# A change to a kernel

A Trainium2 kernel in raw Bass. Each change is traced through the code before it is run; then its result is given, and at the end why.

## The inputs

From the reference program:

~~~python
kernel_name = 'mk_seq_postln_d1_jaxref_r4_af8b33'
~~~

The reference program's inputs, by name, type and shape:

~~~text
L0_attn_x: float32 [8, 1024, 256]
L0_attn_Wq1: float32 [256, 256]
L0_attn_Wq2: float32 [256, 256]
L0_attn_Wk1: float32 [256, 256]
L0_attn_Wk2: float32 [256, 256]
L0_attn_Wv: float32 [512, 256]
L0_attn_Wc: float32 [256, 512]
L0_attn_gn_w: float32 [32]
L0_attn_gn_b: float32 [32]
L0_attn_gamma: float32 [32]
L0_attn_lq1: float32 [16, 1, 1]
L0_attn_lk1: float32 [16, 1, 1]
L0_attn_lq2: float32 [16, 1, 1]
L0_attn_lk2: float32 [16, 1, 1]
L0_ffn_wqkv: float32 [2, 256, 1536]
L0_ffn_q_scale: float32 [2, 64]
L0_ffn_k_scale: float32 [2, 64]
L0_ffn_wo: float32 [2, 512, 256]
L0_ffn_ln_g: float32 [2, 256]
L0_ffn_ln_b: float32 [2, 256]
L0_ffn_w1: float32 [2, 256, 1364]
L0_ffn_b1: float32 [2, 1364]
L0_ffn_w2: float32 [2, 682, 256]
L0_ffn_b2: float32 [2, 256]
~~~

## The kernel

This version passes the check below. Parts that the changes do not touch are left out, as marked.

~~~python
import math
from contextlib import ExitStack
import concourse.bass as bass
from concourse import mybir
F32 = mybir.dt.float32
BF16 = mybir.dt.bfloat16
ALU = mybir.AluOpType
ACT = mybir.ActivationFunctionType
AX_X = mybir.AxisListType.X
P = 128
EPS = 1e-5
NEG = -3.0e38
START = 64
HEADS = 16
# ... lines 15 to 24 left out
LHEADS = 8
LD = 64
WIN = 8
HID = 682
HB = 6
HP = -(-HID // HB)
NORM_SHIFT = 10
def done(n):
    return n + START
def sent(n):
    return 16 * n + START
# ... lines 36 to 44 left out
    for half in range(2):
# ... lines 46 to 50 left out
SLOTS = 2 * len(PIECES) + 1
BESIDE = (4, 4, 3, 3, 3, 2, 2, 3)
T_AT = 6
AHEAD = 2 * SLOTS - 1
def slot_of(k):
    return k + (k >= T_AT)
# ... lines 57 to 62 stand in the diff
        def sb(name, shape, dt):
            n = 2 if dt == BF16 else 4
            for x in shape[1:]:
                n *= x
            at = (top[0] + 31) // 32 * 32
            top[0] = at + n
            return nc.alloc_sbuf_tensor_at(name, shape, dt, offset=at)
        def sem(name):
            s = ctx.enter_context(nc.semaphore(name))
            counters.append(s)
            return s
        counters = []
        ps = ctx.enter_context(nc.psum_tensor("ps", [P, 8, 512], F32))
# ... lines 76 to 81 left out
        identf = sb("identf", [P, P], F32)
# ... lines 83 to 118 left out
        window = sb("window", [P, 2, 256], F32)
# ... lines 120 to 123 left out
        tabc = sb("tabc", [P, WIN, 4, LD], F32)
        tab = sb("tab", [P, WIN, 4, LD], F32)
        scl = sb("scl", [P, 4, LD], F32)
        lnp = sb("lnp", [P, 2, 2], F32)
        b1 = sb("b1", [HP, 2, HB], F32)
# ... lines 129 to 140 stand in the diff
        sm = sb("sm", [P, 2, 2, 256], F32)
        mxw = sb("mxw", [P, 4, 2], F32)
        sumw = sb("sumw", [P, 4, 2], F32)
        ptw = sb("ptw", [P, 2, 4, P], F32)
        ot = sb("ot", [P, 4, 1024], F32)
# ... lines 146 to 201 left out
        k2_ready = sem("k2_ready")
        tab_done = sem("tab_done")
        xin_ready = sem("xin_ready")
        xs_ready = sem("xs_ready")
        xw_ready = sem("xw_ready")
        qk_full = sem("qk_full")
        v_full = sem("v_full")
        vt_done = sem("vt_done")
        sqw_done = sem("sqw_done")
        ssq_done = sem("ssq_done")
# ... lines 212 to 217 stand in the diff
        rot_done = sem("rot_done")
        tq_full = sem("tq_full")
        tq_read = sem("tq_read")
        s_full = sem("s_full")
# ... lines 222 to 225 left out
        t_full = sem("t_full")
        t_read = sem("t_read")
        o_full = sem("o_full")
        o_read = sem("o_read")
        wo_full = sem("wo_full")
        xm_done = sem("xm_done")
# ... lines 232 to 251 left out
        pool_passed = sem("pool_passed")
# ... lines 253 to 256 left out
        def _(sp):
# ... lines 258 to 263 left out
            with sp.Fori(0, nb) as b:
# ... lines 265 to 274 left out
                def max_rows(h):
                    slot = SLOTS - 1 if h == 0 else AHEAD + (h - 1) * SLOTS + (T_AT if h < HEADS - 1 else 0)
# ... lines 277 to 304 left out
            with sp.Fori(0, LAYERS) as l:
# ... lines 306 to 313 left out
                def load(b):
                    lb = l * nb + b
                    sp.wait_ge(xs_ready, done(lb))
                    sp.dma_start(xin[:], d["sx"][bass.ds(lb, 1)].rearrange("a c p t -> p (a c) t")).then_inc(xin_ready, 16)
                def store(b):
                    lb = l * nb + b
# ... lines 320 to 339 left out
        def _(pe):
# ... lines 341 to 343 left out
            def feature_norm(k, src, ready):
                for half in range(2):
                    ready(half)
                    for c in range(2):
                        mmi = pe.matmul(ps[:, 4 + half, :], mean_w[:], src[:, c, half * 512:half * 512 + 512],
                                        start=c == 0, stop=c == 1)
                    mmi.then_inc(mean_full, 1)
                for half in range(2):
                    pe.wait_ge(sq_done, done(k * 2 + half + 1))
                    for c in range(2):
                        mmi = pe.matmul(ps[:, 6 + half, :], mean_w[:], sq[:, c, :], start=c == 0, stop=c == 1)
                    mmi.then_inc(var_full, 1)
            with pe.Fori(0, nb) as b:
# ... lines 357 to 359 left out
                for s in range(QKV_SLOTS):
# ... lines 361 to 367 left out
                    for kc in range(2):
                        if 8 <= s < 16:
                            blk = s - 8
                            mmi = pe.matmul(ps[:, s % 4, :], xt[:, kc, blk * P:(blk + 1) * P], wv[:, kc, :],
                                            start=kc == 0, stop=kc == 1)
                        else:
                            c, n, half = k // 8, k % 8 // 2, k % 2
                            mmi = pe.matmul(ps[:, s % 4, :], wqk[:, kc, n, c, :], xt[:, kc, half * 512:half * 512 + 512],
# ... lines 376 to 390 left out
                def scores(g, u, kb, i):
                    if kb == 0 and i == 0:
                        pe.wait_ge(mrow_ready, sent(2 * g + 2))
                    pe.wait_ge(exp_done, done(g * 16 + 2 * kb + i - 1))
                    for half, lo, hi in halves(kb):
                        mmi = pe.matmul(ps[:, 2 * i + half, lo - half * 512:hi - half * 512],
                                        kt[0:KALL, u, i, kb * P:(kb + 1) * P], qt[0:KALL, u, i, lo:hi],
                                        start=True, stop=True)
                    mmi.then_inc(st_full, 1)
                def values(g, u, kb, n):
                    half, lo, hi = halves(kb)[n]
                    if kb == 0:
                        pe.wait_ge(ev_done, done(g * 2 + (half - 1)))
                    if n == 0:
                        if kb == 0:
                            pe.wait_ge(vs_ready, done(g + 1))
                        pe.wait_ge(masked, done(g * 8 + kb + 1))
                    for q in range(4):
                        i = q % 2
                        w = vs[:, u % 2, kb, i, :] if q < 2 else ones[:]
                        mmi = pe.matmul(ps[32 * q:32 * q + 32, 4 + half, lo - half * 512:hi - half * 512], w,
                                        pt[:, kb % 2, i, lo:hi], start=kb == 0, stop=kb == 4 * half + 3)
                    if n == len(halves(kb)) - 1:
                        mmi.then_inc(pv_done, 1)
                def group(g0, slots, last):
                    for u in range(UNROLL):
# ... lines 417 to 420 left out
                        slot, parity, k = slots + u * SLOTS, 1 + u, 0
                        for kb in range(8):
# ... lines 423 to 425 left out
                            elif one:
                                steps = [(scores, (nxt, un, 0, 0)), (scores, (nxt, un, 0, 1))] + steps
                            if one and not two and kb == 1:
                                max_transpose(nxt, slot, parity)
                            for n, (step, args) in enumerate(steps):
                                step(*args)
                                while two and k < sum(BESIDE[:kb]) + BESIDE[kb] * (n + 1) // len(steps):
                                    if k == T_AT:
                                        max_transpose(nxt, slot + k, parity + k)
                                    piece(g + 2, (u + 2) % UNROLL, k, slot + slot_of(k), parity + slot_of(k))
# ... lines 436 to 442 left out
                scores(h0, 0, 0, 0)
                scores(h0, 0, 0, 1)
                with pe.Fori(0, HEADS // UNROLL - 1) as j:
# ... lines 446 to 449 left out
                for n, (oc, half) in enumerate([(0, 0), (1, 0), (0, 1), (1, 1)]):
                    if n == 0:
                        pe.wait_ge(yn_done, done(b * 4 + 4))
                    for f in range(4):
                        mmi = pe.matmul(ps[:, n, :], wc[:, f, oc * P:(oc + 1) * P], ya[:, f, half * 512:half * 512 + 512],
                                        start=f == 0, stop=f == 3)
# ... lines 456 to 462 stand in the diff
                    lb = pe.snap(l * nb + b)
                    def project(par, n):
                        for kc in range(2):
                            mmi = pe.matmul(ps[:, n, :], xw[:, par, kc, :], wqkv[:, kc, n * 512:n * 512 + 512],
                                            start=kc == 0, stop=kc == 1)
                        return mmi
# ... lines 469 to 548 stand in the diff
                            pe.wait_ge(tq_read, done(W0 + WIN))
                        for f in range(4):
                            mmi = pe.matmul(ps[:, n, :], wo[:, f, oc * P:(oc + 1) * P], ot[:, f, half * 512:half * 512 + 512],
                                            start=f == 0, stop=f == 3)
                        mmi.then_inc(wo_full, 1)
                    for half in range(2):
# ... lines 555 to 561 stand in the diff
                        pe.wait_ge(fs_done, done(lb * 2 + half + 1))
                        for kc in range(2):
                            mmi = pe.matmul(ps[:, 6 + half, :], mean_w[:], sqf[:, kc, :], start=kc == 0, stop=kc == 1)
                        mmi.then_inc(fv_full, 1)
                    for half in range(2):
                        pe.wait_ge(hn_done, done(lb * 4 + 2 * half + 2))
                        for j in range(HB):
                            k = half * HB + j
                            for a, (full, free) in enumerate(((a_full, hh_done), (g_full, ge_done))):
                                if k >= 2:
                                    pe.wait_ge(free, done(lb * 12 + k - 1))
                                for kc in range(2):
                                    mmi = pe.matmul(ps[0:HP, 2 * a + k % 2, :], w1[:, kc, a, j, :],
                                                    cn[:, kc, half * 512:half * 512 + 512], start=kc == 0, stop=kc == 1)
                                mmi.then_inc(full, 1)
                    for half in range(2):
                        pe.wait_ge(hh_done, done(lb * 12 + (half + 1) * HB))
                        for oc in range(2):
                            for j in range(HB):
                                mmi = pe.matmul(ps[:, 4 + 2 * half + oc, :], w2[:, j, oc * P:(oc + 1) * P], hh[:, half, j, :],
                                                start=j == 0, stop=j == HB - 1)
                            mmi.then_inc(w2_full, 1)
                    pe.wait_ge(xo_done, done(lb * 4 + 4))
            with pe.Fori(0, nb) as b:
                feature_norm(b + nb, zc, lambda half: pe.wait_ge(zsum_done, done(b + 1)))
        @block.scalar
        def _(act):
            act.wait_ge(w_ready, sent(N_W))
# ... lines 590 to 603 left out
            with act.Fori(0, nb) as b:
# ... lines 605 to 624 left out
                def exps(g, kb):
                    for i in range(2):
                        act.wait_ge(st_full, done(g * 16 + 2 * kb + i + 1))
                        if i == 0:
                            act.wait_ge(pv_done, done(g * 8 + kb - 1))
                        act.activation(pt[:, kb % 2, i, kb * P:1024],
                                       ps[:, 2 * i:2 * i + 2, :].rearrange("p a q -> p (a q)")[:, kb * P:1024],
                                       ACT.Exp, scale=SCALE).then_inc(exp_done, 1)
                def copy_out(g, half):
# ... lines 634 to 636 left out
                    act.activation(ev[:, half * 512:half * 512 + 512], ps[:, 4 + half, :], ACT.Copy).then_inc(ev_done, 1)
                def invert(g):
                    act.wait_ge(ev_done, done(g * 2 + 2))
                    act.activation(rb[:, :], ev[64:128, :], ACT.Ln).then_inc(ln_done, 1)
                    act.wait_ge(ln_done, done(g + 1))
                    act.activation(rb[:, :], rb[:, :], ACT.Exp, scale=-1.0).then_inc(rb_done, 1)
                def group(g0, first, last):
                    for u in range(UNROLL):
                        g = g0 + u
                        for kb in range(8):
                            exps(g, kb)
# ... lines 648 to 654 left out
                with act.Fori(1, HEADS // UNROLL) as j:
                    group(act.snap(b * HEADS + j * UNROLL), False, False)
                g = act.snap(b * HEADS + HEADS - 1)
                copy_out(g, 1)
                invert(g)
                act.wait_ge(bnag_done, done(b * 4 + 4))
                act.activation(gl[:, :], mv[:, :, 1], ACT.Ln, bias=eps_c[:, 0:1]).then_inc(gl_done, 1)
# ... lines 662 to 734 stand in the diff
                            act.wait_ge(fv_full, done(lb * 2 + half))
                        act.activation(sqf[:, :, :], cn[:, :, half * 512:half * 512 + 512], ACT.Square).then_inc(fs_done, 1)
                        act.wait_ge(fv_full, done(lb * 2 + half + 1))
                        if half:
                            act.wait_ge(fn_done, done(lb * 2 + half))
                        act.activation(rlf[:, :], ps[:, 6 + half, :], ACT.Ln, bias=eps_c[:, 0:1]).then_inc(fl_done, 1)
                        act.wait_ge(fl_done, done(lb * 2 + half + 1))
                        act.activation(rlf[:, :], rlf[:, :], ACT.Exp, scale=-0.5).then_inc(fr_done, 1)
                        act.wait_ge(fn_done, done(lb * 2 + half + 1))
                        for kc in range(2):
                            act.activation(cn[:, kc, half * 512:half * 512 + 512], cn[:, kc, half * 512:half * 512 + 512],
                                           ACT.Identity, scale=lnp[:, 0, kc:kc + 1], bias=lnp[:, 1, kc:kc + 1]).then_inc(hn_done, 1)
                    for k in range(2 * HB):
# ... lines 748 to 753 stand in the diff
        def _(dve):
            dve.memset(mc[:, :, :, :], NEG).then_inc(const_ready, 1)
            dve.memset(kt[96:128, :, :, :], -1.0).then_inc(const_ready, 1)
            dve.wait_ge(w_ready, sent(N_W))
            dve.tensor_copy(ident_b[:], identf[:]).then_inc(ident_ready, 1)
            dve.tensor_tensor(lam_t[:, :, :], lam_in[:, 0:2, :], lam_in[:, 2:4, :], ALU.mult).then_inc(lam_ready, 1)
            dve.wait_ge(lam_ready, done(2))
            dve.tensor_scalar(lam_t[:, :, :], lam_t[:, :, :], 1.0, None, ALU.add).then_inc(lam_ready, 1)
# ... lines 762 to 766 left out
            dve.tensor_scalar(nlam[:, :, :], lam_t[:, 0, :].unsqueeze(2).broadcast_to([P, HEADS, VC]),
                              -LAMBDA_INIT, None, ALU.add).then_inc(lam_ready, 1)
            dve.tensor_tensor(gsc[:, :], gnp[:, 0:2], gnp[:, 2:3].broadcast_to([P, 2]), ALU.mult).then_inc(lam_ready, 1)
            dve.wait_ge(lam_ready, done(7))
            dve.tensor_scalar(gsc[:, :], gsc[:, :], 1.0 - LAMBDA_INIT, None, ALU.mult).then_inc(lam_ready, 1)
            dve.wait_ge(lam_ready, done(8))
            dve.wait_ge(const_ready, done(8))
            def feature_norm(k, src):
                for half in range(2):
                    zh = src[:, :, half * 512:half * 512 + 512]
                    dve.wait_ge(mean_full, done(k * 2 + half + 1))
                    dve.tensor_tensor(zh, zh, ps[:, 4 + half, :].unsqueeze(1).broadcast_to([P, 2, 512]),
# ... lines 779 to 784 left out
            with dve.Fori(0, nb) as b:
# ... lines 786 to 820 left out
                def normalise(g, u):
                    dve.wait_ge(rb_done, done(g + 1))
                    dve.wait_ge(y_ready[u % 2], sent(g - u % 2))
                    dve.tensor_tensor(wy[:, u % 2, :], ev[0:64, :], rb[:, :], ALU.mult).then_inc(wy_done, 1)
# ... lines 825 to 832 left out
                def heads(g0, slots, first, last):
                    for u in range(UNROLL):
                        g = g0 + u
                        slot, parity = slots + u * SLOTS, 1 + u
# ... lines 837 to 854 left out
                normalise(g0 + UNROLL - 1, 1)
                for p in range(2):
                    dve.wait_ge(y_ready[p], sent((b + 1) * HEADS))
                for j in range(4):
                    dve.tensor_tensor(ya[:, j, :], ya[:, j, :], yb[:, j, :], ALU.add).then_inc(ysum_done, 1)
# ... lines 860 to 863 left out
                    dve.sem_inc(dve_passed, 1)
                    dve.bn_aggr(mv[:, j, :], bs[:, j, :, :].rearrange("p a s -> p (a s)")).then_inc(bnag_done, 1)
                dve.wait_ge(gr_done, done(b + 1))
                dve.tensor_scalar(ga[:, :], gl[:, :], gsc[:, 0:1], None, ALU.mult).then_inc(ga_done, 1)
                dve.wait_ge(ga_done, done(b + 1))
                dve.tensor_tensor(gb[:, :], mv[:, :, 0], ga[:, :], ALU.mult).then_inc(gt_done, 1)
                dve.wait_ge(gt_done, done(b + 1))
                dve.tensor_scalar(gb[:, :], gb[:, :], -1.0, gsc[:, 1:2], ALU.mult, ALU.add).then_inc(gb_done, 1)
                dve.wait_ge(gb_done, done(b + 1))
                for j in range(4):
                    dve.tensor_scalar(ya[:, j, :], ya[:, j, :], ga[:, j:j + 1], gb[:, j:j + 1],
                                      ALU.mult, ALU.add).then_inc(yn_done, 1)
                for n, (oc, half) in enumerate([(0, 0), (1, 0), (0, 1), (1, 1)]):
                    dve.wait_ge(out_full, done(b * 4 + n + 1))
                    dve.tensor_tensor(z[:, oc, half * 512:half * 512 + 512], ps[:, n, :],
                                      xt[:, oc, half * 512:half * 512 + 512], ALU.add).then_inc(z_done, 1)
# ... lines 880 to 886 stand in the diff
                dve.wait_ge(tab_done, done(l + 1))
                dve.sem_inc(dve_passed, 1)
# ... lines 889 to 975 stand in the diff
                        dve.wait_ge(fr_done, done(lb * 2 + half + 1))
                        dve.tensor_tensor(ch, ch, rlf[:, :].unsqueeze(1).broadcast_to([P, 2, 512]), ALU.mult).then_inc(fn_done, 1)
                    for k in range(2 * HB):
                        dve.wait_ge(a_full, done(lb * 12 + k + 1))
                        dve.wait_ge(ge_done, done(lb * 12 + k + 1))
                        dve.scalar_tensor_tensor(hh[:, k // HB, k % HB, :], ps[0:HP, k % 2, :], b1[:, 0, k % HB:k % HB + 1],
                                                 ge[:, k % 2, :], ALU.add, ALU.mult).then_inc(hh_done, 1)
                    dve.wait_ge(storedb, sent(lb * 2))
                    for half in range(2):
# ... lines 985 to 991 stand in the diff
                dve.wait_ge(z_ready, sent(b * 2 + 2))
                dve.tensor_tensor(zc[:], zc[:], xin[:], ALU.add).then_inc(zsum_done, 1)
                feature_norm(b + nb, zc)
        @block.gpsimd
        def _(pool):
            for s in counters:
                pool.sem_inc(s, START)
# ... lines 999 to 1004 left out
            pool.affine_select(out=causal[:], in_=causal[:], compare_op=ALU.is_ge, fill=NEG, base=512 - P,
                               pattern=[[-1, 512]], channel_multiplier=1).then_inc(const_ready, 1)
            pool.wait_ge(lam_ready, done(8))
            with pool.Fori(0, nb) as b:
# ... lines 1009 to 1014 left out
                def place_values(g, h, par, i):
                    v = va[:, :, bass.ds(h * VC, VC)]
                    if i == 0:
                        pool.wait_ge(pv_done, done((g - 1) * 8))
                        pool.sem_inc(pool_passed, 1)
                        pool.tensor_copy(vs[:, par, :, 0, :], v)
                    else:
                        pool.tensor_tensor(vs[:, par, :, 1, :], v, nlam[:, bass.ds(h, 1), :].broadcast_to([P, 8, VC]),
                                           ALU.mult).then_inc(vs_ready, 1)
# ... lines 1024 to 1026 left out
                def heads(g0, hh, last):
                    for u in range(UNROLL):
                        g = g0 + u
                        for kb in range(8):
                            pool.wait_ge(exp_done, done(g * 16 + 2 * kb + 2))
                            pool.sem_inc(pool_passed, 1)
# ... lines 1033 to 1035 left out
                            if kb < 2 and not (last and u == UNROLL - 1):
                                place_values(g + 1, hh + u + 1, (u + 1) % 2, kb)
                with pool.Fori(0, HEADS // UNROLL - 1) as j:
                    heads(pool.snap(b * HEADS + j * UNROLL), pool.snap(j * UNROLL), False)
                heads(pool.snap(b * HEADS + HEADS - UNROLL), HEADS - UNROLL, True)
            pool.wait_ge(stored, sent(nb * 2))
# ... lines 1042 to 1048 stand in the diff
                                   pattern=[[-1, P]], channel_multiplier=1)
                i = pool.affine_select(out=prev, in_=prev, compare_op=ALU.is_ge, fill=NEG, base=0,
                                       pattern=[[1, P]], channel_multiplier=-1)
            i.then_inc(k2_ready, 1)
            with pool.Fori(0, LAYERS) as l:
                with pool.Fori(0, nb) as b:
                    W0 = pool.snap((l * nb + b) * WIN)
                    def combine(W):
# ... lines 1057 to 1066 stand in the diff
                        pool.sem_inc(pool_passed, 1)
# ... lines 1068 to 1073 stand in the diff
                    with pool.Fori(0, WIN // 2 - 1) as j:
                        w = pool.snap(j * 2)
                        W = pool.snap(W0 + w)
                        for par in range(2):
                            combine(W + par)
                            tokens(w + (par + 2), W + (par + 2), par)
                    combine(W0 + (WIN - 2))
                    combine(W0 + (WIN - 1))
def rotary_tables(np):
    f = np.float32
    n = WIN * P
    half = np.arange(0, LD, 2, dtype=f)
    inv = f(1.0) / f(10000.0) ** (half / f(LD))
    t = np.arange(n, dtype=f)
    ang = t[:, None] * inv[None, :]
    base = (half + f(0.4 * LD)) / f(1.4 * LD)
    decay = base[None, :].astype(f) ** ((t - n // 2) / f(64.0))[:, None]
    cos, sin = np.cos(ang), np.sin(ang)
    up = f(2.0 ** NORM_SHIFT)
# ... lines 1093 to 1097 left out
    return tab.reshape(WIN, P, 4, LD).transpose(1, 0, 2, 3)
def layouts(inp):
# ... lines 1100 to 1102 left out
    nb = f["attn_x"].shape[0]
# ... lines 1104 to 1110 left out
    out["lam"] = np.broadcast_to(lam, (P, 4, HEADS))
# ... lines 1112 to 1139 left out
    nb = laid["x"].shape[0]
# ... lines 1141 to 1150 left out
~~~

## The check

Each version is built for the chip and then run in the instruction-level simulator with its race detector on. The run must end, and the outputs must be finite and agree with the reference within bounds. A version can fail by a data race, a semaphore race, a deadlock, NaN or inf, wrong values, a read of memory that it has not written, or a refusal by the build. The simulator fills memory that was never written with NaN and refuses most reads of bytes that still belong to an earlier tile.

## Change 1, to the kernel above

~~~diff
--- before.py
+++ after.py
@@ -57,6 +57,10 @@
 def bank_of(slot):
     return 6 + slot % 2
 QKV_SLOTS = 24
+def keys_slot(W, w):
+    return W * 5 if w == 0 else W * 5 - 1
+def probs_slot(W, hp, last):
+    return W * 5 + hp + (2 if hp == 3 and not last else 1)
 def program(nc, d, nb):
     with ExitStack() as ctx:
         top = [nc.sbuf_base]
@@ -129,12 +133,15 @@
         b2 = sb("b2", [P, 2], F32)
         xin = sb("xin", [P, 2, 1024], F32)
         xs = sb("xs", [P, 2, 1025], F32)
+        xm = sb("xm", [P, 2, 1025], F32)
         xw = sb("xw", [P, 2, 2, P], F32)
         sqw = sb("sqw", [P, 1024], F32)
         ra = sb("ra", [P, 2, LHEADS, LD], F32)
         rr = sb("rr", [P, 2, LHEADS, LD], F32)
         rn = sb("rn", [P, 2 * LHEADS], F32)
+        lnn = sb("lnn", [P, 2 * LHEADS], F32)
         rn2 = sb("rn2", [P, 2 * LHEADS], F32)
+        nt = sb("nt", [P, 2 * LHEADS], F32)
         qp = sb("qp", [P, 2, 4, P], F32)
         kp = sb("kp", [P, 4, 2, P], F32)
         vt = sb("vt", [P, 2, 512], F32)
@@ -212,6 +219,7 @@
         ssc_done = sem("ssc_done")
         lnq_done = sem("lnq_done")
         rn_done = sem("rn_done")
+        nt_done = sem("nt_done")
         ra_done = sem("ra_done")
         rr_done = sem("rr_done")
         rsum_done = sem("rsum_done")
@@ -456,7 +464,7 @@
                     mmi.then_inc(out_full, 1)
                 feature_norm(b, z, lambda half: pe.wait_ge(z_done, done(b * 4 + 2 * half + 2)))
             with pe.Fori(0, LAYERS) as l:
-                pe.wait_ge(k2_ready, done(4))
+                pe.wait_ge(k2_ready, done(5))
                 pe.wait_ge(wl_ready, sent((l + 1) * N_L))
                 pe.sem_inc(pe_passed, 1)
                 with pe.Fori(0, nb) as b:
@@ -469,80 +477,92 @@
                     def queries_keys(W, par):
                         pe.wait_ge(xw_ready, done(W + 1))
                         pe.wait_ge(ra_done, done(W * 3))
+                        pe.wait_ge(sqw_done, done(W))
                         project(par, 0)
                         project(par, 1).then_inc(qk_full, 1)
                     def values(W, par):
                         pe.wait_ge(vt_done, done(W))
                         project(par, 2).then_inc(v_full, 1)
-                    def transpose_qk(W, par):
+                    def transpose_qk(W, w):
                         pe.wait_ge(rot_done, done(W + 1))
+                        pe.wait_ge(t_read, done(keys_slot(W, w)))
+                        for hp in range(4):
+                            mmi = pe.transpose(ps[:, 6, hp * P:(hp + 1) * P],
+                                               rr[:, 1, 2 * hp:2 * hp + 2, :].rearrange("p h e -> p (h e)"), identf[:])
+                        mmi.then_inc(t_full, 1)
+                        pe.wait_ge(tq_read, done(W))
                         for hp in range(4):
                             mmi = pe.transpose(ps[:, 3, hp * P:(hp + 1) * P],
                                                rr[:, 0, 2 * hp:2 * hp + 2, :].rearrange("p h e -> p (h e)"), identf[:])
                         mmi.then_inc(tq_full, 1)
-                        pe.wait_ge(t_read, done(W * 5))
-                        for hp in range(4):
-                            mmi = pe.transpose(ps[:, 6, hp * P:(hp + 1) * P],
-                                               rr[:, 1, 2 * hp:2 * hp + 2, :].rearrange("p h e -> p (h e)"), identf[:])
-                        mmi.then_inc(t_full, 1)
-                    def scores(W, par, hp, first):
+                    def scores(W, w, hp):
+                        first = w == 0
                         if hp == 0:
+                            pe.wait_ge(t_read, done(keys_slot(W, w) + 1))
                             pe.wait_ge(tq_read, done(W + 1))
-                            pe.wait_ge(t_read, done(W * 5 + 1))
                         pe.wait_ge(s_read, done(W * 4 + hp - 1))
                         n = P if first else 256
                         for q in range(2):
                             mmi = pe.matmul(ps[:, 4 + hp % 2, q * 256:q * 256 + n], qp[:, q, hp, :],
                                             kp[:, hp, :, :].rearrange("p a k -> p (a k)")[:, 0:n], start=True, stop=True)
                         mmi.then_inc(s_full, 1)
-                    def transpose_p(W, par, hp, first):
+                    def transpose_p(W, w, hp):
+                        slot = probs_slot(W, hp, w == WIN - 1)
                         pe.wait_ge(p_ready, done(W * 4 + hp + 1))
-                        pe.wait_ge(t_read, done(W * 5 + hp + 1))
+                        pe.wait_ge(t_read, done(slot))
                         for q in range(2):
-                            for a in range(1 if first else 2):
+                            for a in range(1 if w == 0 else 2):
                                 mmi = pe.transpose(ps[:, 6, (2 * q + a) * P:(2 * q + a + 1) * P],
                                                    sm[:, hp % 2, q, a * P:(a + 1) * P], identf[:])
                         mmi.then_inc(t_full, 1)
-                    def weigh(W, par, hp, first):
+                    def weigh(W, w, hp):
+                        n = 1 if w == 0 else 2
                         if hp == 0:
                             pe.wait_ge(vt_done, done(W + 1))
                             pe.wait_ge(o_read, done(W))
-                        pe.wait_ge(t_read, done(W * 5 + hp + 2))
-                        for a in range(1 if first else 2):
+                        pe.wait_ge(t_read, done(probs_slot(W, hp, w == WIN - 1) + 1))
+                        for a in range(n):
                             for q in range(2):
                                 mmi = pe.matmul(ps[64 * q:64 * q + 64, 7, hp * P:(hp + 1) * P],
                                                 vt[:, a, (2 * hp + q) * LD:(2 * hp + q + 1) * LD],
-                                                ptw[:, hp % 2, 2 * q + a, :], start=a == 0, stop=first or a == 1)
+                                                ptw[:, hp % 2, 2 * q + a, :], start=a == 0, stop=a == n - 1)
                         mmi.then_inc(o_full, 1)
-                    def attend(W, par, first=False, last=False):
-                        if not last:
-                            queries_keys(W + 1, 1 - par)
-                        scores(W, par, 0, first)
-                        scores(W, par, 1, first)
-                        if not last:
+                    def attend(W, w):
+                        par, more = w % 2, w < WIN - 1
+                        if more:
                             values(W + 1, 1 - par)
-                        transpose_p(W, par, 0, first)
-                        scores(W, par, 2, first)
-                        weigh(W, par, 0, first)
-                        transpose_p(W, par, 1, first)
-                        scores(W, par, 3, first)
-                        weigh(W, par, 1, first)
-                        transpose_p(W, par, 2, first)
-                        weigh(W, par, 2, first)
-                        transpose_p(W, par, 3, first)
-                        weigh(W, par, 3, first)
-                        if not last:
-                            transpose_qk(W + 1, 1 - par)
+                        transpose_p(W, w, 0)
+                        scores(W, w, 2)
+                        weigh(W, w, 0)
+                        if w < WIN - 2:
+                            queries_keys(W + 2, par)
+                        transpose_p(W, w, 1)
+                        scores(W, w, 3)
+                        weigh(W, w, 1)
+                        transpose_p(W, w, 2)
+                        if more:
+                            transpose_qk(W + 1, w + 1)
+                        weigh(W, w, 2)
+                        transpose_p(W, w, 3)
+                        if more:
+                            scores(W + 1, w + 1, 0)
+                        weigh(W, w, 3)
+                        if more:
+                            scores(W + 1, w + 1, 1)
                     W0 = pe.snap(lb * WIN)
                     queries_keys(W0, 0)
                     values(W0, 0)
+                    queries_keys(W0 + 1, 1)
                     transpose_qk(W0, 0)
-                    attend(W0, 0, first=True)
-                    with pe.Fori(0, WIN // 2 - 1) as j:
+                    scores(W0, 0, 0)
+                    scores(W0, 0, 1)
+                    attend(W0, 0)
+                    with pe.Fori(0, 2) as j:
                         W1 = pe.snap(W0 + j * 2 + 1)
                         attend(W1, 1)
-                        attend(W1 + 1, 0)
-                    attend(W0 + (WIN - 1), 1, last=True)
+                        attend(W1 + 1, 2)
+                    for w in (5, 6, 7):
+                        attend(W0 + w, w)
                     for n, (oc, half) in enumerate([(0, 0), (1, 0), (0, 1), (1, 1)]):
                         if n == 0:
                             pe.wait_ge(o_read, done(W0 + WIN))
@@ -555,7 +575,7 @@
                         pe.wait_ge(xm_done, done(lb * 4 + 2 * half + 2))
                         for kc in range(2):
                             mmi = pe.matmul(ps[:, 4 + half, :], mean_w[:],
-                                            xs[:, kc, 1 - kc + half * 512:1 - kc + half * 512 + 512],
+                                            xm[:, kc, 1 - kc + half * 512:1 - kc + half * 512 + 512],
                                             start=kc == 0, stop=kc == 1)
                         mmi.then_inc(fm_full, 1)
                     for half in range(2):
@@ -662,73 +682,79 @@
                 act.wait_ge(gl_done, done(b + 1))
                 act.activation(gl[:, :], gl[:, :], ACT.Exp, scale=-0.5).then_inc(gr_done, 1)
                 feature_norm(b, z)
-            act.preload_act_table_set("natural_log_exp_and_others")
             with act.Fori(0, LAYERS) as l:
                 act.wait_ge(wl_ready, sent((l + 1) * N_L))
-                act.wait_ge(k2_ready, done(4))
+                act.wait_ge(k2_ready, done(5))
                 with act.Fori(0, nb) as b:
+                    act.preload_act_table_set("natural_log_exp_and_others")
                     lb = act.snap(l * nb + b)
                     def squares(W):
                         act.wait_ge(qk_full, done(W + 1))
                         act.activation(sqw[:, :], ps[:, 0:2, :].rearrange("p a q -> p (a q)"), ACT.Square).then_inc(sqw_done, 1)
                     def inverse_norms(W):
                         act.wait_ge(ssc_done, done(W + 1))
-                        act.activation(rn[:, :], rn[:, :], ACT.Ln, scale=float(2 ** (2 * NORM_SHIFT))).then_inc(lnq_done, 1)
+                        act.activation(lnn[:, :], rn[:, :], ACT.Ln).then_inc(lnq_done, 1)
                         act.wait_ge(lnq_done, done(W + 1))
-                        act.activation(rn2[:, :], rn[:, :], ACT.Exp, scale=-0.5).then_inc(rn_done, 1)
+                        act.wait_ge(rot_done, done(W))
+                        act.activation(rn2[:, :], lnn[:, :], ACT.Exp, scale=-0.5).then_inc(rn_done, 1)
                     def values(W, par):
                         act.wait_ge(v_full, done(W + 1))
                         act.wait_ge(o_full, done(W * 4))
                         act.activation(vt[:, par, :], ps[:, 2, :], ACT.Copy).then_inc(vt_done, 1)
-                    def place_qk(W, par):
+                    def place_qk(W, w):
+                        act.wait_ge(t_full, done(keys_slot(W, w) + 1))
+                        act.activation(kp[:, :, w % 2, :], ps[:, 6, :].rearrange("p (a k) -> p a k", a=4), ACT.Copy).then_inc(t_read, 1)
                         act.wait_ge(tq_full, done(W + 1))
                         for q in range(2):
                             rows = slice(64 * q, 64 * q + 64)
                             i = act.activation(qp[rows, q, :, :], ps[rows, 3, :].rearrange("p (a k) -> p a k", a=4), ACT.Copy)
                         i.then_inc(tq_read, 1)
-                        act.wait_ge(t_full, done(W * 5 + 1))
-                        act.activation(kp[:, :, par, :], ps[:, 6, :].rearrange("p (a k) -> p a k", a=4), ACT.Copy).then_inc(t_read, 1)
-                    def exps(W, hp, first):
+                    def exps(W, w, hp):
                         act.wait_ge(s_read, done(W * 4 + hp + 1))
-                        n = P if first else 256
+                        n = P if w == 0 else 256
                         for q in range(2):
                             i = act.activation(sm[:, hp % 2, q, 0:n], sm[:, hp % 2, q, 0:n], ACT.Exp, scale=-1.0,
                                                bias=mxw[:, hp, q:q + 1], accum_out=sumw[:, hp, q:q + 1])
                         i.then_inc(e_done, 1)
-                    def place_p(W, hp, first):
-                        act.wait_ge(t_full, done(W * 5 + hp + 2))
+                    def place_p(W, w, hp):
+                        act.wait_ge(t_full, done(probs_slot(W, hp, w == WIN - 1) + 1))
                         act.wait_ge(o_full, done(W * 4 + hp - 1))
-                        n = 1 if first else 2
+                        n = 1 if w == 0 else 2
                         act.activation(ptw[:, hp % 2, :, :].rearrange("p (q a) k -> p q a k", q=2)[:, :, 0:n, :],
                                        ps[:, 6, :].rearrange("p (q a k) -> p q a k", q=2, a=2)[:, :, 0:n, :],
                                        ACT.Copy).then_inc(t_read, 1)
-                    def attend(W, par, first=False, last=False):
-                        if not last:
-                            squares(W + 1)
-                        exps(W, 0, first)
-                        if not last:
-                            inverse_norms(W + 1)
-                        exps(W, 1, first)
-                        place_p(W, 0, first)
-                        exps(W, 2, first)
-                        place_p(W, 1, first)
-                        exps(W, 3, first)
-                        place_p(W, 2, first)
-                        place_p(W, 3, first)
-                        if not last:
-                            values(W + 1, 1 - par)
-                            place_qk(W + 1, 1 - par)
+                    def attend(W, w):
+                        more = w < WIN - 1
+                        exps(W, w, 0)
+                        exps(W, w, 1)
+                        if more:
+                            values(W + 1, 1 - w % 2)
+                        place_p(W, w, 0)
+                        exps(W, w, 2)
+                        place_p(W, w, 1)
+                        if w < WIN - 2:
+                            squares(W + 2)
+                        exps(W, w, 3)
+                        place_p(W, w, 2)
+                        if more:
+                            place_qk(W + 1, w + 1)
+                        place_p(W, w, 3)
+                        if w < WIN - 2:
+                            inverse_norms(W + 2)
                     W0 = act.snap(lb * WIN)
                     squares(W0)
                     inverse_norms(W0)
                     values(W0, 0)
+                    squares(W0 + 1)
                     place_qk(W0, 0)
-                    attend(W0, 0, first=True)
-                    with act.Fori(0, WIN // 2 - 1) as j:
+                    inverse_norms(W0 + 1)
+                    attend(W0, 0)
+                    with act.Fori(0, 2) as j:
                         W1 = act.snap(W0 + j * 2 + 1)
                         attend(W1, 1)
-                        attend(W1 + 1, 0)
-                    attend(W0 + (WIN - 1), 1, last=True)
+                        attend(W1 + 1, 2)
+                    for w in (5, 6, 7):
+                        attend(W0 + w, w)
                     for half in range(2):
                         act.wait_ge(fc_done, done(lb * 4 + 2 * half + 2))
                         if half:
@@ -748,6 +774,7 @@
                         act.wait_ge(g_full, done(lb * 12 + k + 1))
                         act.wait_ge(hh_done, done(lb * 12 + k - 1))
                         act.activation(ge[:, k % 2, :], ps[0:HP, 2 + k % 2, :], ACT.Gelu, bias=b1[:, 1, k % HB:k % HB + 1]).then_inc(ge_done, 1)
+            act.preload_act_table_set("natural_log_exp_and_others")
             with act.Fori(0, nb) as b:
                 feature_norm(b + nb, zc)
         @block.vector
@@ -880,7 +907,7 @@
                 feature_norm(b, z)
             with dve.Fori(0, LAYERS) as l:
                 dve.wait_ge(wl_ready, sent((l + 1) * N_L))
-                dve.wait_ge(k2_ready, done(4))
+                dve.wait_ge(k2_ready, done(5))
                 dve.tensor_tensor(tab[:, :, :, :].rearrange("p w a e -> p w (a e)"), tabc[:, :, :, :].rearrange("p w a e -> p w (a e)"),
                                   scl[:, :, :].rearrange("p a e -> p (a e)").unsqueeze(1).broadcast_to([P, WIN, 4 * LD]),
                                   ALU.mult).then_inc(tab_done, 1)
@@ -889,87 +916,91 @@
                 with dve.Fori(0, nb) as b:
                     lb = dve.snap(l * nb + b)
                     W0 = dve.snap(lb * WIN)
-                    dve.wait_ge(xin_ready, sent(lb + 1))
-                    dve.tensor_copy(xs[:, :, 1:1025], xin[:, :, :]).then_inc(xs_ready, 1)
                     def norms(W):
                         dve.wait_ge(sqw_done, done(W + 1))
+                        dve.wait_ge(rot_done, done(W))
                         dve.reduce_sum(rn[:, :], sqw[:, :].rearrange("p (h e) -> p h e", e=LD), AX_X).then_inc(ssq_done, 1)
                         dve.wait_ge(ssq_done, done(W + 1))
-                        dve.tensor_scalar(rn[:, :], rn[:, :], 1e-24, None, ALU.max).then_inc(ssc_done, 1)
+                        dve.tensor_scalar(rn[:, :], rn[:, :], 1e-24, float(2 ** (2 * NORM_SHIFT)),
+                                          ALU.max, ALU.mult).then_inc(ssc_done, 1)
                     def rotate(w, W, k):
                         src = ps[:, 0:2, :].rearrange("p a (h e) -> p a h e", e=LD)
                         t = tab[:, bass.ds(w, 1), :, :].rearrange("p w (a s) e -> p (w a) s e", s=2)
                         if k == 0:
                             dve.wait_ge(rsum_done, done(W))
-                            dve.wait_ge(sqw_done, done(W + 1))
+                            dve.wait_ge(qk_full, done(W + 1))
                             dve.tensor_tensor(ra[:, :, :, :], src, t[:, :, 0:1, :].broadcast_to([P, 2, LHEADS, LD]),
                                               ALU.mult).then_inc(ra_done, 1)
                         else:
                             if k == 1:
                                 dve.wait_ge(tq_full, done(W))
-                                dve.wait_ge(t_full, done(W * 5 - 4))
                             lo, frm = (0, 32) if k == 1 else (32, 0)
                             dve.tensor_tensor(rr[:, :, :, lo:lo + 32], src[:, :, :, frm:frm + 32],
                                               t[:, :, 1:2, lo:lo + 32].broadcast_to([P, 2, LHEADS, 32]),
                                               ALU.mult).then_inc(ra_done, 1)
-                    def largest(W, par, hp, first):
+                    def largest(W, w, hp):
                         dve.wait_ge(s_full, done(W * 4 + hp + 1))
-                        dve.wait_ge(t_full, done(W * 5 + hp))
+                        dve.wait_ge(t_full, done(W * 5 + (-1, 1, 2, 3)[hp]))
                         dve.sem_inc(dve_passed, 1)
-                        n = P if first else 256
+                        n = P if w == 0 else 256
                         for q in range(2):
                             i = dve.tensor_tensor_reduce(out=sm[:, hp % 2, q, 0:n], in0=ps[:, 4 + hp % 2, q * 256:q * 256 + n],
-                                                         in1=window[:, par, 0:n], scale=-1.0, scalar=-NEG,
+                                                         in1=window[:, w % 2, 0:n], scale=-1.0, scalar=-NEG,
                                                          op0=ALU.add, op1=ALU.min, accum_out=mxw[:, hp, q:q + 1])
                         i.then_inc(s_read, 1)
-                    def normalise(W, hp, first):
+                    def normalise(W, w, hp):
                         dve.wait_ge(e_done, done(W * 4 + hp + 1))
                         dve.reciprocal(sumw[:, hp, :], sumw[:, hp, :]).then_inc(rc_done, 1)
                         dve.wait_ge(rc_done, done(W * 4 + hp + 1))
-                        n = P if first else 256
+                        n = P if w == 0 else 256
                         for q in range(2):
                             i = dve.tensor_scalar(sm[:, hp % 2, q, 0:n], sm[:, hp % 2, q, 0:n], sumw[:, hp, q:q + 1], None, ALU.mult)
                         i.then_inc(p_ready, 1)
-                    def attend(w, W, par, first=False, last=False):
-                        nx = not last
-                        largest(W, par, 0, first)
-                        if nx:
-                            norms(W + 1)
-                        largest(W, par, 1, first)
-                        if nx:
-                            rotate(w + 1, W + 1, 0)
-                        normalise(W, 0, first)
-                        largest(W, par, 2, first)
-                        if nx:
-                            rotate(w + 1, W + 1, 1)
-                        normalise(W, 1, first)
-                        largest(W, par, 3, first)
-                        if nx:
-                            rotate(w + 1, W + 1, 2)
-                        normalise(W, 2, first)
-                        normalise(W, 3, first)
+                    def attend(W, w, at):
+                        largest(W, w, 1)
+                        normalise(W, w, 0)
+                        normalise(W, w, 1)
+                        largest(W, w, 2)
+                        normalise(W, w, 2)
+                        if w < WIN - 2:
+                            rotate(at + 2, W + 2, 0)
+                        largest(W, w, 3)
+                        if w < WIN - 2:
+                            norms(W + 2)
+                        normalise(W, w, 3)
+                        if w < WIN - 2:
+                            rotate(at + 2, W + 2, 1)
+                            rotate(at + 2, W + 2, 2)
+                        if w < WIN - 1:
+                            largest(W + 1, w + 1, 0)
                         dve.wait_ge(o_full, done(W * 4 + 4))
-                        dve.tensor_copy(ot[:, :, bass.ds(w * P, P)], ps[:, 7, :].rearrange("p (a q) -> p a q", a=4)).then_inc(o_read, 1)
-                    norms(W0)
+                        dve.tensor_copy(ot[:, :, bass.ds(at * P, P)], ps[:, 7, :].rearrange("p (a q) -> p a q", a=4)).then_inc(o_read, 1)
                     for k in range(3):
                         rotate(0, W0, k)
-                    attend(0, W0, 0, first=True)
-                    with dve.Fori(0, WIN // 2 - 1) as j:
+                    norms(W0)
+                    rotate(1, W0 + 1, 0)
+                    norms(W0 + 1)
+                    rotate(1, W0 + 1, 1)
+                    rotate(1, W0 + 1, 2)
+                    largest(W0, 0, 0)
+                    attend(W0, 0, 0)
+                    with dve.Fori(0, 2) as j:
                         odd = dve.snap(j * 2 + 1)
                         W1 = dve.snap(W0 + odd)
-                        attend(odd, W1, 1)
-                        attend(odd + 1, W1 + 1, 0)
-                    attend(WIN - 1, W0 + (WIN - 1), 1, last=True)
+                        attend(W1, 1, odd)
+                        attend(W1 + 1, 2, odd + 1)
+                    for w in (5, 6, 7):
+                        attend(W0 + w, w, w)
                     for n, (oc, half) in enumerate([(0, 0), (1, 0), (0, 1), (1, 1)]):
                         dve.wait_ge(wo_full, done(lb * 4 + n + 1))
                         xh = xs[:, oc, 1 + half * 512:1 + half * 512 + 512]
-                        dve.tensor_tensor(xh, ps[:, n, :], xh, ALU.add).then_inc(xm_done, 1)
+                        dve.tensor_tensor(xm[:, oc, 1 + half * 512:1 + half * 512 + 512], ps[:, n, :], xh, ALU.add).then_inc(xm_done, 1)
                     dve.wait_ge(xm_done, done(lb * 4 + 4))
                     for half in range(2):
                         dve.wait_ge(fm_full, done(lb * 2 + half + 1))
                         for kc in range(2):
                             dve.tensor_tensor(cn[:, kc, half * 512:half * 512 + 512],
-                                              xs[:, kc, 1 - kc + half * 512:1 - kc + half * 512 + 512],
+                                              xm[:, kc, 1 - kc + half * 512:1 - kc + half * 512 + 512],
                                               ps[:, 4 + half, :], ALU.subtract).then_inc(fc_done, 1)
                     for half in range(2):
                         ch = cn[:, :, half * 512:half * 512 + 512]
@@ -985,7 +1016,7 @@
                         for oc in range(2):
                             dve.wait_ge(w2_full, done(lb * 4 + half * 2 + oc + 1))
                             dve.scalar_tensor_tensor(xo[:, oc, half * 512:half * 512 + 512], ps[:, 4 + 2 * half + oc, :],
-                                                     b2[:, oc:oc + 1], xs[:, oc, 1 + half * 512:1 + half * 512 + 512],
+                                                     b2[:, oc:oc + 1], xm[:, oc, 1 + half * 512:1 + half * 512 + 512],
                                                      ALU.add, ALU.add).then_inc(xo_done, 1)
                     dve.wait_ge(xo_done, done(lb * 4 + 4))
             with dve.Fori(0, nb) as b:
@@ -1042,7 +1073,8 @@
             pool.memset(window[:], 0.0).then_inc(k2_ready, 1)
             pool.memset(qp[:], 0.0).then_inc(k2_ready, 1)
             pool.memset(xs[:, :, 0:1], 0.0).then_inc(k2_ready, 1)
-            pool.wait_ge(k2_ready, done(3))
+            pool.memset(xm[:, :, 0:1], 0.0).then_inc(k2_ready, 1)
+            pool.wait_ge(k2_ready, done(4))
             for par in range(2):
                 own, prev = window[:, par, par * P:(par + 1) * P], window[:, par, (1 - par) * P:(2 - par) * P]
                 pool.affine_select(out=own, in_=own, compare_op=ALU.is_ge, fill=NEG, base=0,
@@ -1057,10 +1089,18 @@
                         pool.wait_ge(ra_done, done(W * 3 + 3))
                         flat = lambda t: t[:, :, :, :].rearrange("p a h e -> p (a h e)")
                         pool.tensor_tensor(flat(rr), flat(ra), flat(rr), ALU.add).then_inc(rsum_done, 1)
+                        pool.wait_ge(rn_done, done(W + 1))
+                        pool.tensor_tensor(nt[:, :], rn2[:, :], rn2[:, :], ALU.mult).then_inc(nt_done, 1)
+                        pool.wait_ge(nt_done, done(W * 4 + 1))
+                        pool.tensor_tensor(nt[:, :], nt[:, :], rn[:, :], ALU.mult).then_inc(nt_done, 1)
+                        pool.wait_ge(nt_done, done(W * 4 + 2))
+                        pool.tensor_scalar(nt[:, :], nt[:, :], -0.5, 1.5, ALU.mult, ALU.add).then_inc(nt_done, 1)
+                        pool.wait_ge(nt_done, done(W * 4 + 3))
+                        pool.tensor_tensor(nt[:, :], nt[:, :], rn2[:, :], ALU.mult).then_inc(nt_done, 1)
+                        pool.wait_ge(nt_done, done(W * 4 + 4))
                         pool.wait_ge(rsum_done, done(W + 1))
-                        pool.wait_ge(rn_done, done(W + 1))
                         r3 = rr[:, :, :, :].rearrange("p a h e -> p (a h) e")
-                        pool.tensor_tensor(r3, r3, rn2[:, :].unsqueeze(2).broadcast_to([P, 2 * LHEADS, LD]),
+                        pool.tensor_tensor(r3, r3, nt[:, :].unsqueeze(2).broadcast_to([P, 2 * LHEADS, LD]),
                                            ALU.mult).then_inc(rot_done, 1)
                     def tokens(w, W, par):
                         pool.wait_ge(v_full, done(W - 1))
@@ -1068,6 +1108,10 @@
                         for kc in range(2):
                             i = pool.tensor_copy(xw[:, par, kc, :], xs[:, kc, bass.ds(w * P + (1 - kc), P)])
                         i.then_inc(xw_ready, 1)
+                    pool.wait_ge(xin_ready, sent(l * nb + b + 1))
+                    pool.wait_ge(xm_done, done((l * nb + b) * 4))
+                    pool.sem_inc(pool_passed, 1)
+                    pool.tensor_copy(xs[:, :, 1:1025], xin[:, :, :]).then_inc(xs_ready, 1)
                     pool.wait_ge(xs_ready, done(l * nb + b + 1))
                     tokens(0, W0, 0)
                     tokens(1, W0 + 1, 1)
~~~

### Trace

1. The diff, hunk by hunk.
- `keys_slot`, `probs_slot`: new numbering of bank 6 uses (`t_full`/`t_read`).
- Buffers `xm` (8200 B per partition), `lnn`, `nt`; semaphore `nt_done`.
- PE: `k2_ready` target 5; window pipeline reordered over banks 0-7; mean matmul reads `xm`.
- ACT: table preload moved, `lnn`, `place_qk` order, new `attend` order, `values` body unchanged.
- DVE: `norms`, `rotate`, `largest` waits changed; the `xs` copy removed; `xm` written, and read by `cn` and `xo`.
- Pool: memset of `xm` column 0, Newton step in `nt`, the `xs` copy moved here.

2. `k2_ready`. Pool increments at window, qp, xs and xm: 4, matching `pool.wait_ge(k2_ready, done(4))`. The last affine_select gives 5, matching the three engines' `done(5)`. Closed.

3. `xs` and `xm`. Is the Pool copy into `xs` ordered against the readers of the previous batch? DVE is the only outside reader, in the `xm` add; `pool.wait_ge(xm_done, done((l * nb + b) * 4))` covers it. DVE's read of the new `xs` follows `wo_full`, which follows PE's `xw_ready` waits, which follow Pool's `xs_ready` wait. Column 0 of `xm` is memset before `k2_ready` 5; columns 1..1024 are written by the four adds before `fm_full` or the `xo` add. For half 1, kc=1, PE reads columns 512..1023; column 512 comes from half 0, already waited. Closed.

4. Slots of bank 6. PE order from W=0: keys(0), P0, P1, P2, keys(1), P3, then P0 of window 1. `keys_slot(0,0)`=0; probs 1, 2, 3; `keys_slot(1,1)`=4; P3 = 0+3+2 = 5; window 1's P0 = 6. At w=7 (W=7), P3 = 35+3+1 = 39, and the next batch's keys are 8*5 = 40. No slot is skipped or doubled. ACT's printed order is place_p 0, 1, 2, `place_qk(W + 1, w + 1)`, place_p 3, the same sequence. Closed.

5. Reuse of `sm`. `largest` uses `(-1, 1, 2, 3)[hp]`. hp=2 needs P0 (slot 5W+1) full: 5W+2, given. hp=3 needs 5W+3, given. hp=0 needs the previous P2 (slot 5W-2): 5W-1, given. hp=1 needs the previous P3 (slot 5W): 5W+1, given. Closed.

6. Norms. `rn` is rewritten by `norms(W)` after `rot_done` done(W), so Pool's `nt * rn` of W-1 is over. `rn2` is rewritten after the same wait in `inverse_norms`. `nt_done` rises by 4 a window: 4W+1 to 4W+4 match the four increments. The scale 2^20 now sits in `rn` itself, so y(1.5 - 0.5 r y^2) refines rsqrt(r) consistently. All `nt` operands are SBUF, legal for Pool. Closed.

7. `rotate` k=0 now waits `qk_full` done(W+1) in place of `sqw_done` done(W+1). ACT's `squares` waits the same `qk_full` and reads `ps[:, 0:2, :]`; DVE reads the same two banks. What orders them? In the prologue, `rotate(0, W0, k)` precedes `norms(W0)`, so nothing printed does. The Trainium skill's PSUM page says ScalarE read with VectorE read on one bank and quadrant raises a collision. That is a hardware hazard between two reads; whether the race detector reports it is not shown. It stays open as a possible B.

8. `sqw` reuse. `squares(W0 + 1)` on ACT follows `inverse_norms(W0)`, which waits `ssc_done` done(W0+1), after DVE's reduce. In steady state `inverse_norms` of the previous window also precedes. Closed.

9. `kp` and `qp`. `place_qk(W+1)` overwrites the previous window's half, needed by scores(W,3). PE issues `scores(W, w, 3)` before `transpose_qk(W + 1, w + 1)`, and the skill's TensorE page says matmuls complete in program order, so `t_full` covers it. Closed.

10. `vt` and ACT's `values`. The unchanged body is
`act.wait_ge(v_full, done(W + 1))`
`act.wait_ge(o_full, done(W * 4))`.
The call in the new `attend` is `values(W + 1, 1 - w % 2)`, between `exps(W, w, 1)` and `place_p(W, w, 0)`. Formerly it stood after `place_p(W, 3, first)`. Does the wait still resolve? Take W0=0, w=0: the call waits `v_full` at done(2) and `o_full` at done(4).

11. Who raises `o_full` to 4? PE's `weigh` ends with one `mmi.then_inc(o_full, 1)` per hp, so four per window; DVE's `o_full` wait at done(W*4+4) before copying bank 7 agrees. The target needs weigh(0,0..3). `weigh(0, 0, 0)` waits `t_read` at done(`probs_slot(0,0,False)` + 1) = done(2). The first `t_read` comes from `place_qk(W0, 0)`; the second is the increment in `place_p(0, 0, 0)`. That instruction is behind `values(1, 1)` on ACT's own queue.

12. Could something else supply it? Printed `t_read` increments exist only in ACT's `place_qk` and `place_p`. `o_full` stands at done(0) on entry, since no weigh has run. So ACT waits for `o_full` 4, PE waits in weigh(0,0) for `t_read` 2, and `t_read` stays at 1. The cycle closes regardless of timing.

13. Are the earlier steps reachable? PE: QK(0), V(0), QK(1) after `ra_done` 3 and `sqw_done` 1, keys and queries transposes, scores 0 and 1. ACT: squares, norms, vt(0) (`o_full` done(0) passes), squares(1), place_qk(0), norms(1), exps 0 and 1. DVE supplies `largest` 0 and 1. All these waits are met, PE issues values(1) with `vt_done` 1, so `v_full` reaches 2 and ACT halts at `o_full`.

14. The wait is real protection: weigh(W) with a=0 and 1 reads both halves of `vt`, one holding window W-1, and `vt` still has two halves. It cannot pass early.

15. Weighing: the ACT-PE cycle in the first window is certain on every schedule. The shared read of banks 0-1 in step 7 would be earlier, but depends on timing and on read-read collisions being reported. The run is expected to stop with ACT in `values(W0 + 1)`, PE in `weigh(W0, 0, 0)`, and DVE in `largest(W0, 0, 2)` or soon after.

Verdict before the run: it deadlocks (chance of passing: 3 in 100).

### Result

The version failed with a data race.

~~~text
PsumBankConflict: PSUM bank conflict (core 0): Activation READ(ps) and the earlier DVE READ(ps) both use PSUM bank 0, partitions 0-31, and nothing orders them: the earlier instruction is DVE instruction #6150 and engine Activation is only synchronized with DVE instructions through #6146.
Prior Instruction I-8039 : DVE TensorTensor out=[dt.float32@rr_105_set+32:[[1024, 128], [64, 16], [1, 32]]] in=[dt.float32@ps_set:[[4096, 128], [64, 16], [1, 32]], dt.float32@tab_94_set+96:[[2048, 128], [128, 2], [0, 8], [1, 32]]] op=AluOpType.mult  update:S[ra_done]++1
Current Instruction I-5324 : ACT Activation wait:S[qk_full]>=R[Activation_tmp_5321] out=[dt.float32@sqw_103_set:[[1024, 128], [1, 1024]]] in=[dt.float32@ps_set:[[4096, 128], [1, 1024]], 0, 1, 0] func=ActivationFunctionType.Square  update:S[sqw_done]++1
~~~

## Trying a fix

Step 7 found this: Activation's I-5324 is `squares`, DVE's I-8039 is `rotate` at k=2, both reading bank 0 after the same `qk_full`. `rotate` must wait for `sqw_done` again. Steps 10 to 13 name the deadlock behind it; ACT's `values` moves after `place_p(W, w, 3)`.

~~~diff
--- before.py
+++ after.py
@@ -728,6 +728,4 @@
                         exps(W, w, 0)
                         exps(W, w, 1)
-                        if more:
-                            values(W + 1, 1 - w % 2)
                         place_p(W, w, 0)
                         exps(W, w, 2)
@@ -740,4 +738,6 @@
                             place_qk(W + 1, w + 1)
                         place_p(W, w, 3)
+                        if more:
+                            values(W + 1, 1 - w % 2)
                         if w < WIN - 2:
                             inverse_norms(W + 2)
@@ -929,5 +929,5 @@
                         if k == 0:
                             dve.wait_ge(rsum_done, done(W))
-                            dve.wait_ge(qk_full, done(W + 1))
+                            dve.wait_ge(sqw_done, done(W + 1))
                             dve.tensor_tensor(ra[:, :, :, :], src, t[:, :, 0:1, :].broadcast_to([P, 2, LHEADS, LD]),
                                               ALU.mult).then_inc(ra_done, 1)
~~~

All three `rotate` reads now follow `squares`; the next projection still waits for `sqw_done` and `ra_done`. The square of window W+2 needs only `place_p(W, w, 1)`, which DVE has already fed. `values(W + 1)` now follows all four probability copies, so `weigh` can bring `o_full` to 4W+4, and PE needs `vt_done` only in the next window. No count or space changes. The left-out lines and a further hidden race are the remaining risk. Chance of passing: 85 in 100.

The patched version passed the check.

The run confirms both repairs together; neither was tested alone, and the patched version was not run on a chip. It cures the fault. `rotate` gives up reading banks 0 and 1 before the Square completes, and ACT's bank 2 copy gives up its early place. The forecast says the Square of window W+2 "needs only `place_p(W, w, 1)`"; it also waits for `qk_full` at done(W + 3), from PE's `queries_keys(W + 2)`.

## Why change 1 failed

The rule that decides the case is that two engines reading one PSUM bank and quadrant need an order, just as a writer and a reader do. It comes from the message and from the PSUM page of the Trainium skill, which measured ScalarE reads against VectorE reads: they raise `PSUM_COLLISION` when they overlap, and mostly return wrong data. A wait by both readers for the producer's count leaves them unordered. Before the change, `sqw_done` in `rotate` at k == 0, and `norms` called ahead of the rotations, put them after the Square.

The deadlock has its own rule: a wait must not need an increment that depends on a later instruction of the waiting engine. ACT's `values(W + 1, ...)` needs all four `weigh` calls of window W, and those need `place_p` calls that stood behind it in ACT's queue. Before the change it stood after the last of them.

The trace in hindsight. Step 7 had the pair and the missing order, and left open only whether the detector reports it. The message settles that. Step 15 ranked it lower because it "depends on timing", although the detector reports accesses that nothing orders, and this pair comes in the prologue, before any `attend`.

The deadlock of steps 10 to 14 holds on the printed code, but no run shows it: the failing run stopped earlier, and the patched version moves the call.

Step 15's "or soon after" for DVE can be made exact. `largest(W0, 0, 2)` needs `t_full` done(2) and `s_full` done(3), both reached, so DVE would stop in `normalise(W0, 0, 2)` on `e_done`.

No step visited the removed `t_full` wait in `rotate`. It closes, since the key transposes now precede the query transposes on PE and `tq_full` covers both.

To carry over. When a wait on another reader's completion is weakened to the producer's count, check whether the two engines then read one PSUM bank and quadrant unordered, and rank that conflict by where it comes in the program, ahead of a later deadlock.
